# A change to a kernel

A Trainium2 kernel in Tile for eight cores. Each change is traced through the code before it is run; then its result is given, and at the end why.

## The inputs

From the reference program:

~~~python
kernel_name = 'mk_adj_preln_d4_adj_r2_604ab9'
~~~

The reference program's inputs, by name, type and shape, before any split over the cores:

~~~text
x: bfloat16 [4096, 128]
adj: bfloat16 [4096, 4096]
L0_gnn_W: bfloat16 [128, 128]
L0_gnn_b: bfloat16 [128]
L0_gnn_gamma: bfloat16 [128]
L0_gnn_beta: bfloat16 [128]
L1_gnn_W: bfloat16 [128, 128]
L1_gnn_b: bfloat16 [128]
L2_gnn_W: bfloat16 [128, 128]
L2_gnn_B: bfloat16 [128]
L2_gnn_mu: bfloat16 [1]
L2_gnn_sigma: bfloat16 [1]
L3_gnn_weight: bfloat16 [128, 128]
L3_gnn_bias: bfloat16 [128]
~~~

## The kernel

This version passes the check below.

~~~python
import math
from contextlib import ExitStack
import concourse.bass as bass
from concourse import mybir
BF = mybir.dt.bfloat16
F32 = mybir.dt.float32
ACT = mybir.ActivationFunctionType
ALU = mybir.AluOpType
AX = mybir.AxisListType
def input_shard_spec():
    a = ("core_a", "core_b", "hbm")
    return {"x": (a, None), "adj": (a, None)}
def kernel(tc, ins, outs):
    nc = tc.nc
    adj, out = ins["adj"], outs[0]
    G = [list(range(8))]
    with ExitStack() as es:
        pool = es.enter_context(tc.sbuf_pool(name="sb", bufs=1))
        st = es.enter_context(tc.sbuf_pool(name="st", bufs=3))
        ps = es.enter_context(tc.psum_pool(name="ps", bufs=2))
        def T(shape, dt, name, tag=None):
            return pool.tile(shape, dt, name=name, tag=tag or name)
        xn = T([128, 4, 128], BF, "xn")
        nc.sync.dma_start(out=xn[:], in_=ins["x"][:, :].rearrange("(p t) f -> p t f", t=4))
        W = [T([128, 128], BF, n) for n in ["L0_gnn_W", "L1_gnn_W", "L2_gnn_W", "L3_gnn_weight"]]
        nc.scalar.dma_start(out=W[0][:], in_=ins["L0_gnn_W"][:, :])
        b0 = T([128, 128], BF, "b0")
        nc.scalar.dma_start(out=b0[:], in_=bass.AP(ins["L0_gnn_b"], 0, [[0, 128], [1, 128]]))
        nc.scalar.preload_act_table_set("natural_log_exp_and_others")
        raw = [[T([128, 1024], BF, f"raw{t}{c}") for c in range(4)] for t in range(4)]
        adjv = adj[:, :].rearrange("(p t) c -> t p c", t=4)
        for t in range(4):
            for c in range(4):
                nc.sync.dma_start(out=raw[t][c][:], in_=adjv[t][:, c * 1024:(c + 1) * 1024])
        B2 = T([128, 128], BF, "B2")
        musg = T([128, 2], BF, "musg")
        cols = T([128, 3], BF, "cols")
        b3 = T([1, 128], BF, "b3")
        nc.sync.dma_start(out=musg[:, 0:1], in_=bass.AP(ins["L2_gnn_mu"], 0, [[0, 128], [1, 1]]))
        nc.sync.dma_start(out=musg[:, 1:2], in_=bass.AP(ins["L2_gnn_sigma"], 0, [[0, 128], [1, 1]]))
        for k, n in enumerate(["L0_gnn_gamma", "L0_gnn_beta", "L1_gnn_b"]):
            nc.sync.dma_start(out=cols[:, k:k + 1], in_=bass.AP(ins[n], 0, [[1, 128], [1, 1]]))
        for k, n in enumerate(["L1_gnn_W", "L2_gnn_W", "L3_gnn_weight"]):
            nc.sync.dma_start(out=W[k + 1][:], in_=ins[n][:, :])
        nc.sync.dma_start(out=B2[:], in_=bass.AP(ins["L2_gnn_B"], 0, [[0, 128], [1, 128]]))
        nc.sync.dma_start(out=b3[:], in_=bass.AP(ins["L3_gnn_bias"], 0, [[128, 1], [1, 128]]))
        pid = nc.vector.partition_id()
        wz = T([128, 512], BF, "wz")
        nc.vector.memset(wz[:], 0.0)
        ident = T([128, 128], BF, "ident")
        nc.gpsimd.memset(ident[:], 1.0)
        nc.gpsimd.affine_select(out=ident[:], in_=ident[:], pattern=[[-1, 128]], compare_op=ALU.is_equal,
                                fill=0.0, base=0, channel_multiplier=1)
        odiv = T([128, 1], BF, "odiv")
        nc.gpsimd.memset(odiv[:], 1.0 / 128)
        mhalf = T([128, 4], F32, "mhalf")
        nc.gpsimd.memset(mhalf[:], -0.5)
        tiny = T([128, 1], F32, "tiny")
        nc.gpsimd.memset(tiny[:], 1e-12)
        ones = T([128, 128], BF, "ones")
        nc.gpsimd.memset(ones[:], 1.0)
        cen = T([128, 128], BF, "cen")
        nc.vector.tensor_scalar(cen[:], ident[:], -1.0 / 128, None, ALU.add)
        nid = T([128, 128], BF, "nid")
        nc.vector.tensor_scalar(nid[:], ident[:], -1.0, 1.0, ALU.mult, ALU.add)
        bid = T([128, 128], BF, "bid")
        nc.vector.tensor_scalar(bid[:], ident[:], 1e30, None, ALU.mult)
        at = [T([128, 32, 128], BF, f"at{b}") for b in range(4)]
        S = [T([128, 32, 128], BF, f"S{b}") for b in range(4)]
        bnst = T([128, 4, 6], F32, "bnst")
        bnall = T([128, 8, 24], F32, "bnall")
        ev0 = [e[:, h] for e in [T([128, 2, 8, 128], BF, f"ev0{h}", tag=f"evo{h}") for h in range(2)] for h in range(2)]
        def bcst(cc, s, dst, src):
            inc = cc.remote_dma_broadcast_einops(dst, src, remote_sem=s, repeat="R p f -> S p R f")
            cc.wait_inc(s, inc, acquire=[dst])
        def blk(b):
            return slice(b * 128, (b + 1) * 128)
        class Plan:
            now, act, aq, late = 0.0, 0.0, [], []
        P = Plan()
        P.aq, P.late = [], []
        def later(t, fn):
            P.late.append((t, len(P.late), fn))
        def flush(t):
            while True:
                due = [e for e in P.late if e[0] <= t]
                if due:
                    e = min(due)
                    P.late[P.late.index(e)] = (1e9, e[1], None)
                    e[2]()
                    continue
                if P.aq and max(P.act, P.aq[0][0]()) <= t:
                    ready, cost, fn = P.aq.pop(0)
                    P.act = max(P.act, ready()) + cost
                    fn(P.act)
                    continue
                break
        def until(ok):
            t = P.now
            while not ok():
                t += 0.1
                flush(t)
        def step(dt):
            P.now += dt
            flush(P.now)
        xT = T([128, 512], BF, "xT")
        res = [xT]
        def ln_blk(b, Wl, emit, tag="m", onact=False, cent=None):
            lnp = ps.tile([128, 512], F32, name="lnp", tag=tag, bufs=1 if tag[0] == "a" else 2)
            xs = st.tile([128, 128], BF, name="xs")
            sq = st.tile([128, 128], BF, name="sq")
            hh = st.tile([128, 128], BF, name="hh")
            rst = st.tile([128, 1], F32, name="rst")
            rr = list(res)
            cc_ = lnp[:, 0:128]
            def p0():
                if cent is not None:
                    del rr[:2]
                for k, r in enumerate(rr):
                    nc.tensor.matmul(lnp[:, 0:128], lhsT=cen[:], rhs=r[:, blk(b)], start=k == 0, stop=k == len(rr) - 1)
            def p1():
                if onact:
                    nc.scalar.activation(sq[:], cc_, ACT.Square)
                    nc.scalar.activation(hh[:], cc_, ACT.Relu)
                    return
                if cent is None:
                    nc.vector.tensor_copy(xs[:], cc_)
                else:
                    nc.vector.tensor_tensor(xs[:], cc_, cent[:, blk(b)], ALU.add)
                nc.vector.tensor_tensor(sq[:], xs[:], xs[:], ALU.mult)
                nc.vector.tensor_scalar(hh[:], xs[:], 0.0, None, ALU.max)
            def p2():
                nc.tensor.matmul(lnp[:, 256:257], lhsT=sq[:], rhs=odiv[:], start=True, stop=True)
                nc.tensor.matmul(lnp[:, 128:256], lhsT=hh[:], rhs=Wl[:], start=True, stop=True)
            def p3():
                nc.vector.tensor_scalar(rst[:], lnp[:, 256:257], 1e-5, None, ALU.add)
                nc.gpsimd.tensor_tensor(rst[:], rst[:], mhalf[:, 0:1], ALU.pow)
            def p4():
                emit(lnp[:, 128:256], rst)
            return p0, p1, p2, p3, p4
        es.enter_context(tc.manual_schedule(engines={mybir.EngineType.PE, mybir.EngineType.DVE,
                                                     mybir.EngineType.Activation, mybir.EngineType.Pool}))
        colf = T([128, 3], F32, "colf")
        hb1 = T([128, 1], F32, "hb1")
        msf = T([128, 2], F32, "msf")
        gc = T([128, 4], F32, "gc")
        gd = T([128, 3], F32, "gd")
        def consts():
            g = nc.gpsimd
            nc.vector.reciprocal(msf[:], musg[:])
            g.tensor_copy(colf[:], cols[:])
            g.tensor_scalar(hb1[:], colf[:, 2:3], 0.5, None, ALU.mult)
            g.tensor_scalar(gd[:, 0:1], msf[:, 1:2], 0.5 ** 0.5, None, ALU.mult)
            g.tensor_scalar(gc[:, 1:2], msf[:, 0:1], 2.0, None, ALU.mult)
            g.tensor_scalar(gc[:, 2:3], gd[:, 0:1], -1.0, gd[:, 0:1], ALU.mult, ALU.mult)
            g.tensor_scalar(gc[:, 3:4], gc[:, 2:3], msf[:, 0:1], msf[:, 0:1], ALU.mult, ALU.mult)
            g.tensor_scalar(gd[:, 2:3], gc[:, 3:4], math.log(2 / math.pi ** 0.5), None, ALU.add)
            g.tensor_scalar(gd[:, 1:2], gd[:, 0:1], -1.0, msf[:, 0:1], ALU.mult, ALU.mult)
        PB = [0, 2, 3, 1]
        u = [T([128, 4096], F32, f"u{b}") for b in range(4)]
        flat = [[m[b][:].rearrange("p a b -> p (a b)") for b in range(4)] for m in (at, S)]
        def bmask(b):
            nc.vector.tensor_scalar(flat[1][b][:], flat[0][b][:], 0.5, 1e30, ALU.is_ge, ALU.mult)
            d = flat[1][b][:, bass.ds(pid * 512 + b * 128, 128)]
            nc.vector.tensor_tensor(d, d, bid[:], ALU.add)
        def mhalf_(b, h):
            sl = slice(h * 2048, h * 2048 + 2048)
            nc.vector.tensor_scalar(flat[1][b][:, sl], flat[0][b][:, sl], 0.5, None, ALU.is_lt)
        def mask(b, done=False):
            if not done:
                nc.vector.tensor_scalar(flat[1][b][:], flat[0][b][:], 0.5, None, ALU.is_lt)
            d = flat[1][b][:, bass.ds(pid * 512 + b * 128, 128)]
            nc.vector.tensor_tensor(d, d, nid[:], ALU.mult)
        def pre(h, n=1, eng=nc.gpsimd):
            sl = slice(h * 256, (h + n) * 256)
            s_ = flat[1][PB[3]][:, sl]
            eng.tensor_tensor(s_, s_, flat[0][PB[3]][:, sl], ALU.mult)
        def lnop(k, n=2):
            nc.scalar.activation(chunk(u, k, n), chunk(flat[1 if k >= 12 else 0], k, n), ACT.Ln, bias=tiny[:])
        CH = 1024
        nmul = [0] * 16
        def chunk(m, k, n=1):
            b, c = PB[k // 4], k % 4
            return m[b][:, c * CH:(c + n) * CH]
        def ebuf(k, n=1):
            b, c = PB[k // 4], k % 4
            v = u[b][:].bitcast(BF).rearrange("p (c h x) -> p c h x", c=4, h=2)
            return v[:, c:c + n, 0, :]
        seen = set()
        def uop(k, n=2):
            seen.update(("u", k + i) for i in range(n))
            x = chunk(u, k, n)
            nc.scalar.activation(x, x, ACT.Exp, scale=-1.0)
        def qop(k):
            assert ("u", k) in seen
            seen.add(("q", k))
            x = chunk(u, k)
            nc.vector.scalar_tensor_tensor(x, x, gc[:, 1:2], x, ALU.subtract, ALU.mult)
        def eop(k, n=2, gauss=False):
            assert all(("u" if gauss else "q", k + i) in seen for i in range(n)), k
            seen.update(("e", k + i) for i in range(n))
            x = chunk(u, k, n).rearrange("p (c x) -> p c x", c=n)
            y = ebuf(k, n)
            if k < 4 or k >= 12:
                y = chunk(flat[1], k, n).rearrange("p (c x) -> p c x", c=n)
                for i in range(n):
                    nmul[k + i] = 2
            if gauss:
                nc.scalar.activation(y, x, ACT.Derivative_Erf, scale=gd[:, 0:1], bias=gd[:, 1:2])
            else:
                nc.scalar.activation(y, x, ACT.Exp, scale=gc[:, 2:3], bias=gd[:, 2:3])
        def mul(k):
            assert ("e", k) in seen, k
            s_ = chunk(flat[1], k)
            nc.vector.tensor_tensor(s_, s_, ebuf(k)[:, 0, :], ALU.mult)
            nmul[k] = 2
        def badd(k, h):
            assert ("q", k) in seen, k
            sl = slice(h * 512, h * 512 + 512)
            x = chunk(u, k)[:, sl]
            nc.gpsimd.tensor_tensor(x, x, chunk(flat[1], k)[:, sl], ALU.add)
        def pmul(k, h, eng=nc.gpsimd):
            assert ("e", k) in seen, k
            s_ = chunk(flat[1], k)[:, h * 512:(h + 1) * 512]
            eng.tensor_tensor(s_, s_, ebuf(k)[:, 0, h * 512:(h + 1) * 512], ALU.mult)
            nmul[k] += 1
        dn = T([128, 4], F32, "dn")
        d3 = T([128, 4], F32, "d3")
        d3m = T([128, 4], F32, "d3m")
        s0n = T([128, 4, 128], F32, "s0n")
        mine0 = [T([128, 128], BF, f"mine0{b}") for b in range(4)]
        dbc = T([128, 512], F32, "dbc")
        y0 = T([128, 512], F32, "y0")
        with tc.collective(replica_groups=G, shared_outs=ev0 + [bnall[:]], sems=5) as cc:
            def warm(n, tag="acc3"):
                wp = ps.tile([128, 512], F32, name="wp", tag=tag, bufs=1)
                for _ in range(n):
                    nc.tensor.matmul(wp[:], lhsT=wz[:, 0:128], rhs=wz[:], start=True, stop=True)
            warm(6)
            xps = ps.tile([128, 512], BF, name="xps", tag="m")
            for t in range(4):
                nc.tensor.transpose(xps[:, blk(t)], xn[:, t, :], ident[:])
            nc.vector.tensor_copy(xT[:], xps[:])
            warm(2)
            lx = ps.tile([128, 512], F32, name="lnp", tag="m")
            nc.tensor.matmul(lx[:], lhsT=cen[:], rhs=xT[:], start=True, stop=True)
            sq0 = T([128, 512], BF, "sq0", tag="r1")
            hh0 = T([128, 512], BF, "hh0", tag="r2")
            rst0 = T([128, 4], F32, "rst0")
            nc.scalar.activation(sq0[:], lx[:], ACT.Square)
            nc.scalar.activation(hh0[:], lx[:], ACT.Relu)
            def tchunk(b, c):
                n = b * 4 + c
                tp = ps.tile([128, 8, 128], BF, name="tp", tag="m" if n >= 5 and n % 3 == 2 else "tp")
                for k in range(8):
                    rr, q = k // 4, k % 4
                    nc.tensor.transpose(tp[:, k, :], raw[b][c][:, rr * 512 + q:(rr + 1) * 512:4], ident[:])
                nc.vector.tensor_copy(at[b][:, c * 8:(c + 1) * 8, :], tp[:])
            def rchunk(b, c):
                for k in range(c * 8, c * 8 + 8):
                    nc.tensor.matmul(rsps[:, b:b + 1], lhsT=at[b][:, k, :], rhs=ones[:, 0:1], start=k == 0, stop=k == 31)
            def rsum(b):
                nc.vector.tensor_scalar(dn[:, b:b + 1], rsps[:, b:b + 1], 1e-6, None, ALU.add)
                nc.gpsimd.tensor_tensor(dn[:, b:b + 1], dn[:, b:b + 1], mhalf[:, 0:1], ALU.pow)
            def rsend(b):
                nc.vector.tensor_scalar(mine0[b][:], s0n[:, b, :], dn[:, b:b + 1], None, ALU.mult)
                bcst(cc, cc.sems[b], ev0[b], mine0[b][:])
            def rdiag(b):
                nc.gpsimd.tensor_scalar(dg[:, blk(b)], ident[:], dn[:, b:b + 1], None, ALU.mult)
                nc.gpsimd.tensor_copy(dhi[:, blk(b)], dg[:, blk(b)])
                nc.gpsimd.tensor_tensor(dlo[:, blk(b)], dg[:, blk(b)], dhi[:, blk(b)], ALU.subtract)
            def rdbc(b):
                nc.tensor.matmul(dps[:, blk(b)], lhsT=ones[:], rhs=dhi[:, blk(b)], start=True, stop=False)
                nc.tensor.matmul(dps[:, blk(b)], lhsT=ones[:], rhs=dlo[:, blk(b)], start=False, stop=True)
            def rd3():
                nc.vector.tensor_scalar(d3[:], rsps[:, 0:4], 1.0, 1e-30, ALU.add, ALU.max)
                nc.vector.tensor_scalar(d3m[:], rsps[:, 0:4], 1.0, 0.0, ALU.add, ALU.is_gt)
            acc = {}
            def unit0(q, b):
                if q == 0:
                    acc[b] = ps.tile([128, 128], F32, name=f"acc{b}", bufs=1)
                for r in range(8):
                    nc.tensor.matmul(acc[b][:], lhsT=ev0[q][:, r, :], rhs=at[b][:, r * 4 + q, :],
                                     start=q == 0 and r == 0, stop=q == 3 and r == 7)
            tchunk(0, 0)
            lnop(0, 1)
            warm(1)
            pv0 = ps.tile([128, 512], F32, name="lnp", tag="m")
            for b in range(4):
                nc.tensor.matmul(pv0[:, b:b + 1], lhsT=sq0[:, blk(b)], rhs=odiv[:], start=True, stop=True)
            nc.vector.tensor_scalar(rst0[:], pv0[:, 0:4], 1e-5, None, ALU.add)
            nc.gpsimd.tensor_tensor(rst0[:], rst0[:], mhalf[:], ALU.pow)
            pw0 = ps.tile([128, 512], F32, name="lnp", tag="m")
            for b in range(4):
                nc.tensor.matmul(pw0[:, blk(b)], lhsT=hh0[:, blk(b)], rhs=W[0][:], start=True, stop=True)
            rsps = ps.tile([128, 512], F32, name="lnp", tag="m")
            dps = ps.tile([128, 512], F32, name="dps", tag="acc3", bufs=1)
            dg = T([128, 512], F32, "dg", tag="rn")
            dhi = T([128, 512], BF, "dhi")
            dlo = T([128, 512], BF, "dlo")
            sops = {12: [lambda: lnop(4)], 13: [lambda: lnop(6), lambda: uop(4), lambda: uop(6)],
                    17: [lambda: nc.vector.tensor_copy(dbc[:, 0:384], dps[:, 0:384]), lambda: lnop(8), lambda: lnop(10), lambda: uop(8), lambda: uop(10)]}
            units = {14: [(0, 0)], 15: [(0, 1)], 16: [(0, 2), (1, 0)], 17: [(1, 1)]}
            for k in range(1, 18):
                b, c = divmod(k, 4)
                if k < 16:
                    tchunk(b, c)
                if k == 1:
                    lnop(1, 1)
                if k == 3:
                    for j in range(4):
                        nc.vector.scalar_tensor_tensor(s0n[:, j, :], pw0[:, blk(j)], rst0[:, j:j + 1], b0[:], ALU.mult, ALU.add)
                    lnop(2)
                    uop(0)
                    uop(2)
                b2, c2 = divmod(k - 2, 4)
                if k >= 2:
                    rchunk(b2, c2)
                    if c2 == 3:
                        rsum(b2)
                    if c2 == 0 and b2 > 0:
                        rsend(b2 - 1)
                    if c2 == 1 and b2 > 0:
                        rdiag(b2 - 1)
                    if c2 == 3 and b2 > 0:
                        rdbc(b2 - 1)
                for e in units.get(k, []):
                    unit0(*e)
                for fn in sops.get(k, []):
                    fn()
            unit0(1, 2)
            rsend(3)
            rdiag(3)
            consts()
            mask(PB[3])
            for h in range(8):
                pre(h)
            mask(2)
            for e in [(0, 3), (1, 3), (2, 0)]:
                unit0(*e)
            dps = ps.tile([128, 512], F32, name="lnp", tag="m")
            rdbc(3)
            nc.vector.tensor_copy(dbc[:, 384:512], dps[:, 384:512])
            rd3()
            pre(8, 8, nc.vector)
            bmask(PB[0])
            mhalf_(3, 0)
            for e in [(2, 1), (2, 2), (2, 3)]:
                unit0(*e)
            for b in range(4):
                unit0(3, b)
            for b in range(4):
                nc.vector.tensor_tensor(y0[:, blk(b)], acc[b][:], dbc[:, blk(b)], ALU.mult)
                if b > 0:
                    nc.vector.bn_stats(bnst[:, b - 1, :], y0[:, blk(b - 1)])
            nc.vector.bn_stats(bnst[:, 3, :], y0[:, blk(3)])
            bcst(cc, cc.sems[4], bnall[:], bnst[:].rearrange("p a b -> p (a b)"))
        ACTS = [(-0.8, "u", 12, 1), (5.35, "e", 0, 1), (6.4, "e", 1, 1), (6.45, "u", 13, 1), (8.6, "e", 2, 1), (8.65, "e", 3, 1),
                (8.7, "e", 4, 1), (10.0, "e", 5, 1), (16.0, "u", 14, 1), (17.0, "u", 15, 1), (18.605, "g", 6, 2),
                (18.61, "g", 8, 2), (18.615, "g", 10, 1), (18.62, "g", 11, 1), (18.63, "g", 12, 2), (18.64, "g", 14, 2)]
        for t, o, k, n in ACTS:
            later(t, {"u": lambda k=k, n=n: uop(k, n), "e": lambda k=k, n=n: eop(k, n),
                      "g": lambda k=k, n=n: eop(k, n, True)}[o])
        later(18.0, lambda: nc.scalar.preload_act_table_set("erf_derivative"))
        for k, t in enumerate([-0.1, 0.0, 1.2, 2.4, 6.5, 9.8]):
            later(t, lambda k=k: qop(k))
        for k in range(4):
            for h in range(2):
                later([0.1, 0.2, 1.3, 2.5][k], lambda k=k, h=h: badd(k, h))
        for k in (4, 5):
            for h in range(2):
                later([10.2, 11.2][k - 4], lambda k=k, h=h: pmul(k, h))
        for k, t in zip(range(6, 11), [20.9, 20.95, 23.9, 23.95, 25.1]):
            later(t, lambda k=k: mul(k))
        later(26.1, lambda: mul(11))
        later(4.0, lambda: nc.gpsimd.tensor_tensor(d3[:], d3[:], mhalf[:], ALU.pow))
        later(9.5, lambda: mhalf_(3, 1))
        later(10.2, lambda: mask(3, True))
        later(10.3, lambda: nc.vector.tensor_tensor(d3[:], d3[:], d3m[:], ALU.mult))
        ev = [[T([128, 8, 128], BF, f"ev{l}{q}", tag=f"raw{l}{q}") for q in range(4)] for l in range(4)]
        ev4 = [T([128, 8, 2, 128], BF, f"ev4{h}", tag=f"evo{h}") for h in range(2)]
        mine = [[T([128, 128], BF, f"mine{l}{b}") for b in range(4)] for l in range(5)]
        with tc.collective(replica_groups=G, shared_outs=[e[:] for l in ev for e in l] + [e[:] for e in ev4], sems=20) as cc:
            sent = set()
            def send(l, b):
                sent.add((l, b))
                bcst(cc, cc.sems[l * 4 + b], ev[l][b][:], mine[l][b][:])
            ORDER = [(0, 0), (0, 1), (1, 0), (1, 1), (2, 0), (2, 1), (0, 2), (1, 2),
                     (3, 0), (3, 1), (2, 2), (3, 2), (0, 3), (1, 3), (2, 3), (3, 3)]
            UNIT = 0.53
            def agg(l, M, done):
                acc = [ps.tile([128, 128], F32, name=f"acc{b}", bufs=1) for b in range(4)]
                for q, b in ORDER:
                    until(lambda: (l, q) in sent )
                    for r in range(8):
                        nc.tensor.matmul(acc[b][:], lhsT=ev[l][q][:, r, :], rhs=M[b][:, r * 4 + q, :],
                                         start=q == 0 and r == 0, stop=q == 3 and r == 7)
                    step(UNIT)
                    if q == 3:
                        done(b, acc[b])
            r0 = T([128, 512], BF, "r0")
            r1 = T([128, 512], BF, "r1")
            c4 = ps.tile([128, 512], F32, name="c4", tag="m")
            c4s = T([128, 512], F32, "c4s")
            pr = ps.tile([128, 512], F32, name="pr", tag="m")
            rn = T([128, 4, 128], F32, "rn")
            nc.tensor.matmul(c4[:], lhsT=cen[:], rhs=xT[:], start=True, stop=False)
            nc.tensor.matmul(pr[:], lhsT=ones[0:1, :], rhs=b3[:].rearrange("o (a f) -> o a f", a=1).to_broadcast([1, 4, 128]), start=True, stop=False)
            def e_res(r, bs):
                for b in bs:
                    nc.tensor.matmul(pr[:, blk(b)], lhsT=r[:, blk(b)], rhs=ident[:], start=False, stop=r is r1 and b == 3)
            e_res(xT, range(4))
            warm(9)
            later(17.0, lambda: (e_res(r1, range(3)), warm(2, "acc1")))
            later(17.77, lambda: e_res(r1, [3]))
            later(20.2, lambda: nc.vector.tensor_copy(rn[:].rearrange("p a b -> p (a b)"), pr[:]))
            mv = T([128, 2], F32, "mv")
            nc.vector.bn_aggr(mv[:], bnall[:].rearrange("p a b -> p (a b)"))
            ab = T([128, 2], F32, "ab")
            nc.vector.tensor_scalar(ab[:, 0:1], mv[:, 1:2], 1e-5, None, ALU.add)
            nc.gpsimd.tensor_tensor(ab[:, 0:1], ab[:, 0:1], mhalf[:, 0:1], ALU.pow)
            nc.vector.tensor_tensor(ab[:, 0:1], ab[:, 0:1], colf[:, 0:1], ALU.mult)
            nm = T([128, 1], F32, "nm")
            nc.vector.tensor_scalar(nm[:], mv[:, 0:1], -1.0, None, ALU.mult)
            nc.vector.scalar_tensor_tensor(ab[:, 1:2], nm[:], ab[:, 0:1], colf[:, 1:2], ALU.mult, ALU.add)
            res.append(r0)
            def scaled(l, b):
                def emit(pw, rst):
                    nc.vector.tensor_scalar(mine[l][b][:], pw, rst[:], None, ALU.mult)
                    send(l, b)
                return emit
            def relu_bn(b):
                if b % 2 == 0:
                    nc.scalar.activation(r0[:, blk(b)], y0[:, blk(b)], ACT.Relu, bias=ab[:, 1:2], scale=ab[:, 0:1])
                    return
                t0 = st.tile([128, 128], F32, name="t0")
                nc.vector.tensor_scalar(t0[:], y0[:, blk(b)], ab[:, 0:1], ab[:, 1:2], ALU.mult, ALU.add)
                nc.vector.tensor_scalar(r0[:, blk(b)], t0[:], 0.0, None, ALU.max)
            parts = [ln_blk(b, W[1], scaled(0, b), f"acc{b}" if b < 2 else "tp", True) for b in range(4)]
            relu_bn(0)
            relu_bn(1)
            parts[0][0]()
            parts[1][0]()
            parts[0][1]()
            relu_bn(2)
            relu_bn(3)
            warm(1)
            parts[0][2]()
            parts[0][3]()
            parts[1][1]()
            parts[2][0]()
            parts[1][2]()
            parts[1][3]()
            parts[3][0]()
            warm(1)
            parts[2][1]()
            parts[0][4]()
            parts[2][2]()
            parts[2][3]()
            warm(1)
            parts[3][1]()
            parts[1][4]()
            parts[3][2]()
            parts[3][3]()
            parts[2][4]()
            parts[3][4]()
            nc.tensor.matmul(c4[:], lhsT=cen[:], rhs=r0[:], start=False, stop=True)
            e_res(r0, range(4))
            warm(1)
            lnop(12)
            lnop(14)
            later(10.0, lambda: nc.vector.tensor_copy(c4s[:], c4[:]))
            nc.scalar.preload_act_table_set("exp_and_others")
            P.now = 0.0
            flush(P.now)
            def at_time(t):
                P.now = max(P.now, t)
                flush(P.now)
            def silu(dst, a):
                th = st.tile([128, 128], F32, name="th")
                nc.scalar.activation(th[:], a[:], ACT.Tanh, bias=hb1[:], scale=0.5)
                zb = st.tile([128, 128], F32, name="zb")
                nc.vector.tensor_scalar(zb[:], a[:], colf[:, 2:3], 0.5, ALU.add, ALU.mult)
                nc.vector.scalar_tensor_tensor(dst, th[:], 1.0, zb[:], ALU.add, ALU.mult)
            x1 = T([128, 512], BF, "x1")
            def l1a(b, a):
                silu(x1[:, blk(b)], a)
                def rest():
                    pw = ps.tile([128, 128], F32, name="pw", tag="tp")
                    nc.tensor.matmul(pw[:], lhsT=x1[:, blk(b)], rhs=W[1][:], start=True, stop=True)
                    nc.vector.tensor_copy(mine[1][b][:], pw[:])
                    send(1, b)
                later(P.now + (1.0 if b == 1 else 1.2), rest)
            agg(0, at, l1a)
            res.append(r1)
            def chain(b, Wl, emit, t, tag="m", d=(0.0, 0.2, 0.7, 0.8, 1.6), onact=False, cent=None):
                for p, dt in zip(ln_blk(b, Wl, emit, tag, onact, cent), d):
                    later(t + dt, p)
            def l1b(b, a):
                silu(r1[:, blk(b)], a)
                def emit(pw, rst):
                    nc.vector.scalar_tensor_tensor(mine[2][b][:], pw, rst[:], B2[:], ALU.mult, ALU.add)
                    send(2, b)
                t, d = [(1.5, (0.0, 0.05, 0.45, 0.5, 1.25)), (1.5, (0.0, 0.05, 0.5, 0.52, 1.22)),
                        (1.0, (0.0, 0.05, 0.56, 0.61, 1.06)), (0.8, (0.0, 0.05, 0.3, 0.35, 1.2))][b]
                chain(b, W[2], emit, P.now + t, "m" if b == 1 else "tp", d, True)
            agg(1, at, l1b)
            r2 = T([128, 512], BF, "r2")
            res.append(r2)
            def l2(b, a):
                nc.vector.tensor_scalar(r2[:, blk(b)], a[:], math.pi ** 0.5 / 2, None, ALU.mult)
                def emit(pw, rst):
                    nc.vector.tensor_scalar(mine[3][b][:], pw, rst[:], d3[:, b:b + 1], ALU.mult, ALU.mult)
                    send(3, b)
                chain(b, W[3], emit, P.now + 0.5, "tp", cent=c4s, d=(0.0, 0.2, 1.05, 1.1, 2.0))
            acc = [ps.tile([128, 128], F32, name=f"acc{b}", bufs=1) for b in range(4)]
            rdone = set()
            def resid(b):
                rdone.add(b)
                pr2 = ps.tile([128, 128], F32, name="pr2", tag="m")
                nc.tensor.matmul(pr2[:], lhsT=r2[:, blk(b)], rhs=ident[:], start=True, stop=True)
                nc.vector.tensor_tensor(rn[:, b, :], pr2[:], rn[:, b, :], ALU.add)
            outv = out[:, :].rearrange("(r p h b) f -> h p r (b f)", r=8, h=2, b=2, p=128)
            po = {}
            def l2unit(js, b, first, last):
                until(lambda: all((2, q) in sent for q in {j % 4 for j in js}) and all(nmul[4 * PB.index(b) + c] == 2 for c in {j // 8 for j in js}))
                for n, j in enumerate(js):
                    nc.tensor.matmul(acc[b][:], lhsT=ev[2][j % 4][:, j // 4, :], rhs=S[b][:, j, :],
                                     start=first and n == 0, stop=last and n == 7)
                step(UNIT)
                if last:
                    l2(b, acc[b])
                    later(P.now + 2.5, lambda: resid(b))
            def l3unit(q, b):
                until(lambda: (3, q) in sent)
                if q == PB[0]:
                    po[b] = ps.tile([128, 128], F32, name=f"po{b}", tag=f"acc{b}", bufs=1)
                if q == PB[3]:
                    nc.tensor.matmul(po[b][:], lhsT=ident[:], rhs=mine[3][b][:], start=False, stop=False)
                for r in range(8):
                    nc.tensor.matmul(po[b][:], lhsT=at[b][:, r * 4 + q, :], rhs=ev[3][q][:, r, :],
                                     start=q == PB[0] and r == 0, stop=q == PB[3] and r == 7)
                step(UNIT)
                if q == PB[3]:
                    until(lambda: b in rdone)
                    nc.vector.scalar_tensor_tensor(mine[4][b][:], po[b][:], d3[:, b:b + 1], rn[:, b, :], ALU.mult, ALU.add)
                    bcst(cc, cc.sems[16 + b], ev4[b // 2][:, :, b % 2, :], mine[4][b][:])
                    if b % 2:
                        nc.sync.dma_start(out=outv[b // 2], in_=ev4[b // 2][:].rearrange("p r b f -> p r (b f)"))
            def qj(q):
                return [r * 4 + q for r in range(8)]
            at_time(17.9)
            l2unit(qj(0), PB[0], True, False)
            at_time(20.3)
            l2unit(qj(1), PB[0], False, False)
            l2unit(qj(2), PB[0], False, False)
            until(lambda: (2, 3) in sent)
            at_time(21.6)
            l2unit(qj(3), PB[0], False, True)
            at_time(22.8)
            for q in range(4):
                l2unit(qj(q), PB[1], q == 0, q == 3)
            at_time(25.3)
            for h in range(4):
                l2unit(range(h * 8, h * 8 + 8), PB[2], h == 0, h == 3)
            l3unit(PB[0], 0)
            l3unit(PB[0], 2)
            at_time(28.4)
            for h in range(2):
                l2unit(range(h * 8, h * 8 + 8), PB[3], h == 0, h == 3)
            l3unit(PB[0], 3)
            for h in range(2, 4):
                l2unit(range(h * 8, h * 8 + 8), PB[3], h == 0, h == 3)
            l3unit(PB[0], 1)
            for q in PB[1:]:
                for b in PB if q != PB[3] else range(4):
                    l3unit(q, b)
            flush(1e7)
~~~

## The check

Each version is built for the chip and then run in the instruction-level simulator with its race detector on. The run must end, and the outputs must be finite and agree with the reference within bounds. A version can fail by a data race, a semaphore race, a deadlock, NaN or inf, wrong values, a read of memory that it has not written, or a refusal by the build. The simulator fills memory that was never written with NaN and refuses most reads of bytes that still belong to an earlier tile. Tile gives a tile its slot at its first write; tiles of one tag take their slots in the order in which the code first writes them, while other ready work may be reordered; a deadlock over slots is found when the kernel is built. The race detector takes semaphore waits and drains, with what follows from them, as order. Queue order serves between TensorE's matmuls and transposes, except in the row-tile case below; on another engine it does not order a compute instruction's write after an earlier compute instruction's read, whatever the distance. It also counts as data races, when nothing orders them, two engines on one PSUM bank and 32-partition quadrant, reads included; two matmuls from different row tiles of one tiling mode into one bank and quadrant; and two Pool instructions in which different Q7 cores both read or both write the same 16 partitions, the cores being counted from each operand's start partition. A wait on an engine's compute instruction covers its earlier compute instructions. Most reads of SBUF or PSUM bytes last written under another tensor's name are refused, padding included.

## Change 1, to the kernel above

~~~diff
--- before.py
+++ after.py
@@ -159,8 +159,11 @@
         PB = [0, 2, 3, 1]
         u = [T([128, 4096], F32, f"u{b}") for b in range(4)]
         flat = [[m[b][:].rearrange("p a b -> p (a b)") for b in range(4)] for m in (at, S)]
-        def bmask(b):
-            nc.vector.tensor_scalar(flat[1][b][:], flat[0][b][:], 0.5, 1e30, ALU.is_ge, ALU.mult)
+        def bmask(b, h):
+            sl = slice(h * 2048, h * 2048 + 2048)
+            nc.vector.tensor_scalar(flat[1][b][:, sl], flat[0][b][:, sl], 0.5, 1e30, ALU.is_ge, ALU.mult)
+            if h == 0:
+                return
             d = flat[1][b][:, bass.ds(pid * 512 + b * 128, 128)]
             nc.vector.tensor_tensor(d, d, bid[:], ALU.add)
         def mhalf_(b, h):
@@ -299,17 +302,18 @@
             dhi = T([128, 512], BF, "dhi")
             dlo = T([128, 512], BF, "dlo")
             sops = {12: [lambda: lnop(4)], 13: [lambda: lnop(6), lambda: uop(4), lambda: uop(6)],
-                    17: [lambda: nc.vector.tensor_copy(dbc[:, 0:384], dps[:, 0:384]), lambda: lnop(8), lambda: lnop(10), lambda: uop(8), lambda: uop(10)]}
-            units = {14: [(0, 0)], 15: [(0, 1)], 16: [(0, 2), (1, 0)], 17: [(1, 1)]}
+                    17: [lambda: lnop(8), lambda: lnop(10), lambda: uop(8), lambda: uop(10)]}
+            units = {15: [(0, 0)], 17: [(0, 1), (0, 2), (1, 0), (1, 1)]}
             for k in range(1, 18):
                 b, c = divmod(k, 4)
                 if k < 16:
                     tchunk(b, c)
                 if k == 1:
+                    for j in range(4):
+                        nc.scalar.activation(s0n[:, j, :], pw0[:, blk(j)], ACT.Copy, scale=rst0[:, j:j + 1])
+                        nc.gpsimd.tensor_tensor(s0n[:, j, :], s0n[:, j, :], b0[:], ALU.add)
                     lnop(1, 1)
                 if k == 3:
-                    for j in range(4):
-                        nc.vector.scalar_tensor_tensor(s0n[:, j, :], pw0[:, blk(j)], rst0[:, j:j + 1], b0[:], ALU.mult, ALU.add)
                     lnop(2)
                     uop(0)
                     uop(2)
@@ -320,33 +324,37 @@
                         rsum(b2)
                     if c2 == 0 and b2 > 0:
                         rsend(b2 - 1)
-                    if c2 == 1 and b2 > 0:
+                    if c2 == 1 and 0 < b2 < 3:
                         rdiag(b2 - 1)
-                    if c2 == 3 and b2 > 0:
+                    if c2 == 3 and 0 < b2 < 3:
                         rdbc(b2 - 1)
                 for e in units.get(k, []):
                     unit0(*e)
                 for fn in sops.get(k, []):
                     fn()
-            unit0(1, 2)
+            bmask(PB[0], 0)
             rsend(3)
+            mask(PB[3])
+            for h in range(2):
+                pre(h)
+            rdiag(2)
             rdiag(3)
+            for h in range(2, 8):
+                pre(h)
             consts()
-            mask(PB[3])
-            for h in range(8):
-                pre(h)
-            mask(2)
-            for e in [(0, 3), (1, 3), (2, 0)]:
+            bmask(PB[0], 1)
+            for e in [(1, 2), (0, 3), (1, 3), (2, 0), (2, 1)]:
                 unit0(*e)
+            rdbc(2)
+            unit0(2, 2)
+            nc.vector.tensor_copy(dbc[:, 0:384], dps[:, 0:384])
+            rd3()
+            pre(8, 8, nc.vector)
             dps = ps.tile([128, 512], F32, name="lnp", tag="m")
             rdbc(3)
             nc.vector.tensor_copy(dbc[:, 384:512], dps[:, 384:512])
-            rd3()
-            pre(8, 8, nc.vector)
-            bmask(PB[0])
-            mhalf_(3, 0)
-            for e in [(2, 1), (2, 2), (2, 3)]:
-                unit0(*e)
+            mask(2)
+            unit0(2, 3)
             for b in range(4):
                 unit0(3, b)
             for b in range(4):
@@ -355,24 +363,23 @@
                     nc.vector.bn_stats(bnst[:, b - 1, :], y0[:, blk(b - 1)])
             nc.vector.bn_stats(bnst[:, 3, :], y0[:, blk(3)])
             bcst(cc, cc.sems[4], bnall[:], bnst[:].rearrange("p a b -> p (a b)"))
-        ACTS = [(-0.8, "u", 12, 1), (5.35, "e", 0, 1), (6.4, "e", 1, 1), (6.45, "u", 13, 1), (8.6, "e", 2, 1), (8.65, "e", 3, 1),
-                (8.7, "e", 4, 1), (10.0, "e", 5, 1), (16.0, "u", 14, 1), (17.0, "u", 15, 1), (18.605, "g", 6, 2),
-                (18.61, "g", 8, 2), (18.615, "g", 10, 1), (18.62, "g", 11, 1), (18.63, "g", 12, 2), (18.64, "g", 14, 2)]
+            mhalf_(3, 0)
+        ACTS = [(-0.8, "u", 12, 1), (5.35, "u", 13, 1), (6.4, "u", 14, 1), (6.45, "u", 15, 1), (8.6, "e", 0, 2), (8.65, "e", 2, 2),
+                (8.75, "e", 4, 1), (14.0, "e", 5, 1), (15.4, "e", 6, 1), (17.1, "g", 7, 1),
+                (18.61, "g", 8, 2), (18.615, "g", 10, 2), (18.63, "g", 12, 2), (18.64, "g", 14, 2)]
         for t, o, k, n in ACTS:
             later(t, {"u": lambda k=k, n=n: uop(k, n), "e": lambda k=k, n=n: eop(k, n),
                       "g": lambda k=k, n=n: eop(k, n, True)}[o])
-        later(18.0, lambda: nc.scalar.preload_act_table_set("erf_derivative"))
-        for k, t in enumerate([-0.1, 0.0, 1.2, 2.4, 6.5, 9.8]):
+        later(17.05, lambda: nc.scalar.preload_act_table_set("erf_derivative"))
+        for k, t in enumerate([-0.1, 0.0, 1.2, 2.4, 6.5, 9.8, 11.0]):
             later(t, lambda k=k: qop(k))
         for k in range(4):
             for h in range(2):
                 later([0.1, 0.2, 1.3, 2.5][k], lambda k=k, h=h: badd(k, h))
-        for k in (4, 5):
-            for h in range(2):
-                later([10.2, 11.2][k - 4], lambda k=k, h=h: pmul(k, h))
-        for k, t in zip(range(6, 11), [20.9, 20.95, 23.9, 23.95, 25.1]):
+        for k, t in zip(range(4, 11), [14.6, 16.05, 17.7, 20.5, 21.5, 21.55, 23.6]):
             later(t, lambda k=k: mul(k))
-        later(26.1, lambda: mul(11))
+        later(23.65, lambda: pmul(11, 0))
+        later(23.7, lambda: pmul(11, 1, nc.vector))
         later(4.0, lambda: nc.gpsimd.tensor_tensor(d3[:], d3[:], mhalf[:], ALU.pow))
         later(9.5, lambda: mhalf_(3, 1))
         later(10.2, lambda: mask(3, True))
@@ -412,7 +419,7 @@
             e_res(xT, range(4))
             warm(9)
             later(17.0, lambda: (e_res(r1, range(3)), warm(2, "acc1")))
-            later(17.77, lambda: e_res(r1, [3]))
+            later(18.5, lambda: e_res(r1, [3]))
             later(20.2, lambda: nc.vector.tensor_copy(rn[:].rearrange("p a b -> p (a b)"), pr[:]))
             mv = T([128, 2], F32, "mv")
             nc.vector.bn_aggr(mv[:], bnall[:].rearrange("p a b -> p (a b)"))
@@ -501,9 +508,9 @@
                 def emit(pw, rst):
                     nc.vector.scalar_tensor_tensor(mine[2][b][:], pw, rst[:], B2[:], ALU.mult, ALU.add)
                     send(2, b)
-                t, d = [(1.5, (0.0, 0.05, 0.45, 0.5, 1.25)), (1.5, (0.0, 0.05, 0.5, 0.52, 1.22)),
-                        (1.0, (0.0, 0.05, 0.56, 0.61, 1.06)), (0.8, (0.0, 0.05, 0.3, 0.35, 1.2))][b]
-                chain(b, W[2], emit, P.now + t, "m" if b == 1 else "tp", d, True)
+                t, d = [(1.15, (0.0, 0.02, 0.8, 0.85, 1.6)), (1.15, (0.0, 0.02, 0.8, 0.85, 1.6)),
+                        (1.15, (0.0, 0.02, 0.75, 0.8, 1.6)), (0.8, (0.0, 0.02, 0.9, 0.95, 1.7))][b]
+                chain(b, W[2], emit, P.now + t, "m" if b == 1 else "tp", d)
             agg(1, at, l1b)
             r2 = T([128, 512], BF, "r2")
             res.append(r2)
@@ -551,26 +558,22 @@
                 return [r * 4 + q for r in range(8)]
             at_time(17.9)
             l2unit(qj(0), PB[0], True, False)
-            at_time(20.3)
             l2unit(qj(1), PB[0], False, False)
+            at_time(19.0)
             l2unit(qj(2), PB[0], False, False)
-            until(lambda: (2, 3) in sent)
-            at_time(21.6)
+            l2unit(qj(0), PB[1], True, False)
             l2unit(qj(3), PB[0], False, True)
-            at_time(22.8)
-            for q in range(4):
-                l2unit(qj(q), PB[1], q == 0, q == 3)
-            at_time(25.3)
+            for q in range(1, 4):
+                l2unit(qj(q), PB[1], False, q == 3)
             for h in range(4):
                 l2unit(range(h * 8, h * 8 + 8), PB[2], h == 0, h == 3)
+            for h in range(2):
+                l2unit(range(h * 8, h * 8 + 8), PB[3], h == 0, h == 3)
             l3unit(PB[0], 0)
             l3unit(PB[0], 2)
-            at_time(28.4)
-            for h in range(2):
+            for h in range(2, 4):
                 l2unit(range(h * 8, h * 8 + 8), PB[3], h == 0, h == 3)
             l3unit(PB[0], 3)
-            for h in range(2, 4):
-                l2unit(range(h * 8, h * 8 + 8), PB[3], h == 0, h == 3)
             l3unit(PB[0], 1)
             for q in PB[1:]:
                 for b in PB if q != PB[3] else range(4):
~~~

### Trace

1. Hunks in order.
 - `bmask(b, h)`: works on a half of S; the diagonal add only at h=1.
 - `sops[17]` loses the copy `dbc[:, 0:384]` from `dps`; `units` regrouped.
 - s0n moves from k=3 to k=1, split over ScalarE Copy with scale and a GpSimd add; touches pw0 (tag "m"), rst0, b0.
 - `rdiag`/`rdbc` inside the loop limited to `0 < b2 < 3`.
 - Tail after the loop reordered: masks, pre, rdiag(2), rdiag(3), consts, units, then `rdbc(2)`, the dbc copy, the new `dps` on tag "m", `rdbc(3)`.
 - `mhalf_(3, 0)` moves to the end of the first collective, behind its last `bcst`.
 - ACTS, qop, mul and pmul times; `e_res(r1,[3])` to 18.5.
 - l1b chain: new delays, `onact` dropped.
 - l2unit/l3unit order; tags acc0 to acc3.

2. bmask halves. Is all of S[0] written before its diagonal is added to? h=0 writes columns 0:2048 and returns; h=1 writes 2048:4096, then adds at `pid * 512 + b * 128`. PB[0] is 0, and at[0] was complete at n=3. Both calls come before `badd`, whose earliest time is 0.1. Every byte is written before the add, so this closes.

3. s0n at k=1. `pw0` is written by four matmuls before the loop, and rst0 by the GpSimd pow before that. `nc.scalar.activation(s0n[:, j, :], pw0[:, blk(j)], ACT.Copy, scale=rst0[:, j:j + 1])` reads PSUM on ScalarE with a per-partition scale, which is legal. The GpSimd add takes s0n and b0, both in SBUF, so the ban on PSUM for that engine is not touched. b0 is loaded at the top. The reader is `rsend`, first at k=6 (k-2=4, so b2=1, c2=0). Tag "m" first writes run xps, lx, pv0, pw0, rsps (k=2), then tp at n=5; pw0's last reader is now at k=1, before n=5. Nothing is lost here.

4. Where do rdiag and rdbc now run? With b2, c2 = divmod(k-2, 4): rdiag(0) at k=7, rdbc(0) at k=9, rdiag(1) at k=11, rdbc(1) at k=13. At k=17, b2=3 and c2=3; `0 < b2 < 3` is false, so rdbc(2) is skipped. It is now called in the tail. rdiag(2) stands before it in the tail, so dhi and dlo block 2 have a writer. The data dependence is sound; which PSUM tile it targets is another matter.

5. Which tile is `dps` when `rdbc(2)` is called? `rdbc` looks up `dps` at call time. It was made by `dps = ps.tile([128, 512], F32, name="dps", tag="acc3", bufs=1)`, and the rebinding to tag "m" stands after `pre(8, 8, nc.vector)`, later than both `rdbc(2)` and the dbc copy. So those two use the acc3 tile.

6. Who else writes tag acc3? `unit0` with q=0: `acc[b] = ps.tile([128, 128], F32, name=f"acc{b}", bufs=1)`. For b=3 that is name acc3 with no explicit tag. Is its tag acc3? Elsewhere `po{b}` uses `tag=f"acc{b}"` and warm uses "acc3" with bufs=1. The count supports the sharing: m takes 2 banks, tp 2, acc0 to acc3 take 4, in total the 8 banks the Trainium skill gives per partition; a separate tag for these tiles would not fit. So acc[3] and the old dps share a single slot.

7. The order by hand. Loop: k=15 runs (0,0); k=17 runs (0,1), (0,2), (1,0), (1,1); none is b=3 with q=0. The tail list is `[(1, 2), (0, 3), (1, 3), (2, 0), (2, 1)]`. TensorE thus gets unit0(1,2), then unit0(0,3), whose first matmul is acc[3]'s first write and needs the acc3 slot. Then (1,3), (2,0), (2,1), and only then rdbc(2), writing dps[:, 256:384], followed by unit0(2,2) and the VectorE copy `dbc[:, 0:384]`. The slot is freed only after all accessors of the old dps, which include rdbc(2) and that copy.

8. Can rdbc(2) get in front of unit0(0,3)? TensorE stands in `tc.manual_schedule(engines={mybir.EngineType.PE, ...})`, entered well before this block, and the file's `later`/`flush` machinery arranges these engines' code order by hand. On that reading TensorE is issued as written: unit0(0,3) waits for the release, and the release waits for rdbc(2) behind it on the same queue. That is a cycle on one engine. Before the change, rdbc(2) and the copy out both ran at k=17, ahead of unit0(0,3), so the slot was free. The body of manual_schedule is not printed.

9. Remaining tail. The second dps, on "m", needs a slot: rsps keeps one until rd3, and the last tp on "m" (n=14) was consumed by its tensor_copy. rsps is used by rd3 before the new dps is written. No second cycle comes from this tag.

10. ACTS and asserts. `("e", 0, 2)` at 8.6 needs q0 and q1, done at -0.1 and 0.0. e2 with n=2 at 8.65 needs q2, q3 (1.2, 2.4). e4 at 8.75 needs q4 at 6.5; e5 at 14.0 needs q5 at 9.8; e6 at 15.4 needs q6 at 11.0. g7 at 17.1 needs u7, from `uop(6)` with n=2. mul times: k=4 at 14.6, 5 at 16.05, 6 at 17.7, 7 at 20.5, 8 at 21.5, 9 at 21.55, 10 at 23.6, each after its eop. `pmul(11, 0)` and `pmul(11, 1, nc.vector)` add 1 each, so nmul[11] reaches 2. The erf table is preloaded at 17.05, before g7 and after e6. All the asserts hold.

11. mhalf_(3,0) at the end of the first collective precedes mhalf_(3,1) at 9.5 and mask(3, True) at 10.2. S[3] has both halves before the diagonal product.

12. l1b chain without onact: p1 writes xs, sq and hh on VectorE from lnp, and p2 reads sq and hh. p0 to p4 keep their order since the delays rise. In l2unit, qj(0) on PB[1] runs with `first=True` before qj(3) on PB[0]; acc[2] and acc[0] are separate banks. l3unit(0, 2) follows PB[1]'s last unit, and l3unit(0, 1) follows PB[3]'s last, so po{b} never takes a slot whose acc still has units to come.

13. Weighing. The later schedule looks consistent; the fault in the first collective comes before it. acc[3]'s first write is queued ahead of the last accesses of the old dps in a one-slot tag, on an engine whose order is fixed by hand. It depends on no timing. The forecast is a deadlock over slots found while the kernel is built; what is left open is that the builder might move rdbc(2) forward.

Verdict before the run: it deadlocks (chance of passing: 6 in 100).

### Result

The version deadlocked.

~~~text
concourse.bass_interp.DeadlockException: Deadlock detected!
Tile acc3_677 (needed by I-678, InstMatmult from kernel.py::286) is waiting for a slot of tag 'acc3' (without tag= or offset=, a tile's tag is its name) of pool 'ps' (bufs=1); all of that tag's slots are held by dps_266.
If the tiles on a line above must be live at the same time, raise bufs= for their tag or give some of them another tag.
Core 0, ins I-679, InstMatmult from kernel.py::286 deadlocked waiting for instruction I-678, InstMatmult from kernel.py::286 to start in instruction I-679
Core 0, ins I-680, InstMatmult from kernel.py::286 deadlocked waiting for instruction I-679, InstMatmult from kernel.py::286 to start in instruction I-680
Core 0, ins I-688, InstMatmult from kernel.py::286 deadlocked waiting for instruction I-687, InstMatmult from kernels/tile_own_5
~~~

## Trying a fix

Steps 6 to 8 found this fault. In the message, acc3_677, needed by I-678, is the tile that unit0(0, 3) first writes; dps_266 is the first dps, holding tag 'acc3' with bufs=1 until the later rdbc(2) and dbc copy. A repair can put both b=3 units behind that copy.

~~~diff
--- before.py
+++ after.py
@@ -344,9 +344,11 @@
             consts()
             bmask(PB[0], 1)
-            for e in [(1, 2), (0, 3), (1, 3), (2, 0), (2, 1)]:
+            for e in [(1, 2), (2, 0), (2, 1)]:
                 unit0(*e)
             rdbc(2)
             unit0(2, 2)
             nc.vector.tensor_copy(dbc[:, 0:384], dps[:, 0:384])
+            for e in [(0, 3), (1, 3)]:
+                unit0(*e)
             rd3()
             pre(8, 8, nc.vector)
~~~

The last accesses of the old dps now precede unit0(0, 3) in code, and neither waits for a b=3 unit, so the slot comes free. Each accumulator still sees q from 0 to 3, and no tile is added. The risk is a second fault in the retimed chains, which the build had not reached; by the listed times the tp and m slots are released before their next first writes. That leaves moderate doubt. Chance of passing: 86 in 100.

The patched version passed the check.

The run confirms that the deadlock is gone and that the retimed chains pass the check; the patched version was not run on a chip. The patch cures the fault, giving up the place of units (0, 3) and (1, 3) ahead of `rdbc(2)`: they now wait for the VectorE copy. Moving both `rdbc(2)` and the copy ahead of the list would put both b=3 units behind that copy too.

## Why change 1 failed

A tile's first write waits until every access to the tile that holds its slot is done. In a tag with one slot, where one of those accesses stands later on the same hand-ordered engine, the wait cannot end. The rule comes from the message, which names the held slot, and from the order of the lines. In the first kernel `rdbc(2)` and the copy ran at k=17, ahead of `unit0(0, 3)`; that order protected it.

On a chip. The build stops while the instructions are being ordered, so no program exists and nothing reaches a chip.

The trace in hindsight. The forecast was right. Step 7 decided it. Recounted against the code, these hold: rdiag(0) k=7, rdbc(0) k=9, rdiag(1) k=11, rdbc(1) k=13; tag-"m" tp at n=5, 8, 11, 14; eight banks.

Step 6 inferred the default tag from the bank count; the message confirms it. Step 8 rested on the unprinted body of `manual_schedule`; the result settles that `rdbc(2)` was not moved forward. Steps 9 to 12 closed places on which this deadlock does not turn; the patched version keeps those lines and passes, apart from the tail order it repairs.

To carry over. When a hand-scheduled change delays the last uses of a PSUM tile, list every other tile in its tag, untagged ones by name, and check that no first write that needs its slot stands in a hand-ordered queue ahead of those uses, or ahead of work they wait for on any engine. With `bufs=1` every later tile of the tag needs that slot.
